# A change to a kernel

A Trainium2 kernel in Tile for eight cores. Each change is traced through the code before it is run; then its result is given, and at the end why.

## The inputs

From the reference program:

~~~python
kernel_name = 'mk_decoder_postln_d1_seqx_r2_0cd444'
~~~

The reference program's inputs, by name, type and shape, before any split over the cores:

~~~text
x: bfloat16 [8, 512, 512]
ctx_1024: bfloat16 [8, 512, 512]
L0_attn_W: bfloat16 [512, 1536]
L0_xattn_Wq: bfloat16 [512, 1024]
L0_xattn_bq: bfloat16 [1024]
L0_xattn_Wk: bfloat16 [512, 1024]
L0_xattn_bk: bfloat16 [1024]
L0_xattn_Wv: bfloat16 [512, 1024]
L0_xattn_bv: bfloat16 [1024]
L0_xattn_Wo: bfloat16 [1024, 512]
L0_xattn_bo: bfloat16 [512]
L0_ffn_cond: bfloat16 [4, 2048, 256]
L0_ffn_mask: bfloat16 [4, 2048]
L0_ffn_W_shared: bfloat16 [512, 512]
L0_ffn_W_expert: bfloat16 [512, 512]
L0_ffn_W_gate: bfloat16 [512, 7]
L0_ffn_bias: bfloat16 [512]
~~~

## The kernel

This version passes the check below.

~~~python
import contextlib
import numpy as np
import concourse.bass as bass
import concourse.tile as tile
from concourse import mybir
from concourse.libnrt import PhysicalAddress, get_dma_mask_from_physical, logical_to_physical_core_id
BF = mybir.dt.bfloat16
F32 = mybir.dt.float32
AF = mybir.ActivationFunctionType
ALU = mybir.AluOpType
PSUM = bass.MemoryType.PSUM
ET = mybir.EngineType
S = 512
D = 512
H = 16
DK = 64
NT = 4
E1 = 7
ALL, NEAR, FAR = (1, 8), (1, 4), (4, 8)
PIECES = (
    ((ALL, 0, 128),),
    ((ALL, 0, 64), (ALL, 64, 128)),
    ((FAR, 0, 32), (NEAR, 0, 128), (FAR, 32, 80), (FAR, 80, 128)),
    (((1, 2), 0, 128), (FAR, 0, 48), ((2, 4), 0, 128), (FAR, 48, 96), (FAR, 96, 128)),
)
RLO = 1e-30
RHI = 1e25
SC1 = float(1.0 / np.sqrt(512.0))
SC2 = float(1.0 / np.sqrt(8.0))
def batch_of(rank):
    return (rank >> 1 & 1) * 4 + (rank >> 2 & 1) * 2 + (rank & 1)
def input_shard_spec():
    return {
        "x": (("core_b", "core_a", "hbm"), None, None),
        "ctx_1024": (("core_b", "core_a", "hbm"), None, None),
        "L0_ffn_W_shared": (("core_a", "core_b", "hbm"), None),
        "L0_ffn_W_expert": (("core_a", "core_b", "hbm"), None),
    }
def kernel(tc, ins, outs):
    nc = tc.nc
    out = outs[0]
    x_d, ctx_d = ins["x"], ins["ctx_1024"]
    nc.scalar.preload_act_table_set("natural_log_exp_and_others")
    with (
        tc.tile_pool(name="cst", bufs=1) as cst,
        tc.tile_pool(name="wk", bufs=2) as wk,
        tc.tile_pool(name="sm", bufs=4) as sm,
        tc.tile_pool(name="ps", bufs=2, space=PSUM) as ps,
        tc.manual_schedule(engines={ET.PE}),
        contextlib.ExitStack() as es_,
    ):
        xT = cst.tile([128, 4, S], BF, name="xT")
        cT = cst.tile([128, 4, S], BF, name="cT")
        xs = cst.tile([128, NT, D], BF, name="xs")
        wvs = cst.tile([128, 4, D], BF, name="wvs")
        wqT = cst.tile([128, 4, 256], BF, name="wqT")
        wkT = cst.tile([128, 4, 128], BF, name="wkT")
        mine = cst.tile([128, 2, 128], BF, name="mine")
        mall = cst.tile([128, 8, 2, 128], BF, name="mall")
        fr = cst.tile([64, 2, D], BF, name="fr")
        fmine = cst.tile([128, 2, 4, 64], BF, name="fmine")
        fall = cst.tile([128, 8, 2, 4, 64], BF, name="fall")
        wq = cst.tile([128, 4, H * DK], BF, name="wq")
        wk_ = cst.tile([128, 4, H * DK], BF, name="wk_")
        wv = cst.tile([128, 4, H * DK], BF, name="wv")
        wo = cst.tile([128, 8, D], BF, name="wo")
        wg = cst.tile([128, 4, 8], BF, name="wg")
        bqk = cst.tile([16, 128], BF, name="bqk")
        bv = cst.tile([128, H * DK], BF, name="bv")
        bo = cst.tile([128, D], BF, name="bo")
        bf_ = cst.tile([128, D], BF, name="bf_")
        def rows(t):
            return t.rearrange("(a p) f -> p a f", p=128)
        es_m = contextlib.ExitStack()
        es_m.enter_context(tc.manual_schedule(engines={ET.Pool, ET.SP, ET.Activation}))
        w_d = ins["L0_attn_W"]
        wr = rows(w_d[:, :])
        wkr_d = rows(ins["L0_xattn_Wk"][:, :])
        nc.sync.dma_start_transpose(out=xT[:], in_=x_d[0])
        for c in (0, 2):
            nc.scalar.dma_start(out=wvs[:, c:c + 2, :], in_=wr[:, c:c + 2, 2 * D:])
        nc.sync.dma_start_transpose(out=cT[:], in_=ctx_d[0])
        pid = nc.sync.partition_id()
        nc.scalar.copy(wk_[0:1, 0, 0:1], xT[0:1, 0, 0:1])
        for j in range(2):
            nc.scalar.dma_start(out=wk_[:, :, j * 256:(j + 1) * 256], in_=wkr_d[:, :, j * 256:(j + 1) * 256])
        wv_d = rows(ins["L0_xattn_Wv"][:, :])
        nc.scalar.dma_start(out=wv[:, :, 0:512], in_=wv_d[:, :, 0:512])
        warm = wk.tile([128, 512], BF, name="ex")
        nc.vector.memset(warm[:], 0.0)
        identf = cst.tile([128, 128], F32, name="identf")
        ident = cst.tile([128, 128], BF, name="ident")
        nc.gpsimd.memset(identf[:], 1.0)
        nc.gpsimd.affine_select(
            out=identf[:], in_=identf[:], compare_op=ALU.is_equal, fill=0.0,
            base=0, pattern=[[-1, 128]], channel_multiplier=1,
        )
        nc.vector.tensor_copy(ident[:], identf[:])
        ones = cst.tile([128, 1], BF, name="ones")
        nc.vector.memset(ones[:], 1.0)
        nc.vector.memset(wg[:, :, E1:], 0.0)
        pad = cst.tile([128, 8], BF, name="pad")
        nc.vector.memset(pad[:], 0.0)
        nc.vector.memset(pad[:, E1:], -1e30)
        eps = cst.tile([128, 1], F32, name="eps")
        nc.vector.memset(eps[:], 1e-5)
        mhalf = cst.tile([128, 1], F32, name="mhalf")
        nc.vector.memset(mhalf[:], -0.5)
        V = cst.tile([128, NT, H, DK + 1], BF, name="V")
        nc.gpsimd.memset(V[:, :, :, DK:DK + 1], 1.0)
        nc.gpsimd.dma_start(out=bqk[0:8, :], in_=ins["L0_xattn_bq"][:].rearrange("(a p) -> a p", p=128))
        nc.gpsimd.dma_start(out=bqk[8:16, :], in_=ins["L0_xattn_bk"][:].rearrange("(a p) -> a p", p=128))
        nc.sync.dma_start_transpose(out=wkT[:], in_=w_d[bass.ds((pid // 2) * 128, 128), D:2 * D])
        nc.sync.dma_start_transpose(out=wqT[:], in_=w_d[bass.ds((pid % 2) * 256, 256), 0:D])
        def after(t):
            nc.gpsimd.memset(t, 0.0)
        for i, t in enumerate((xT, cT, wkT, wqT)):
            nc.gpsimd.tensor_copy(mall[:, 0, 0, i:i + 1], t[:, 0, 0:1])
        cm = es_m.enter_context(tc.collective(replica_groups=[list(range(8))], shared_outs=[mall[:]], sems=1))
        nc.sync.dma_start(out=wv[:, :, 512:], in_=wv_d[:, :, 512:])
        nc.sync.dma_start(out=bv[:], in_=ins["L0_xattn_bv"][:].unsqueeze(0).to_broadcast([128, H * DK]))
        nc.sync.dma_start(out=wk_[:, :, 512:], in_=wkr_d[:, :, 512:])
        vcopy = nc.vector.tensor_copy
        scopy = nc.scalar.copy
        mm = nc.tensor.matmul
        def bank(nm, tag="mm", shape=(128, 512), dt=F32):
            return ps.tile(list(shape), dt, name=nm, tag=tag, bufs=2)
        pw = bank("pw", "sT", (128, 2, 512))[:, 0, :]
        for i in range(10):
            mm(pw, warm[:, 0:128], warm[:], start=True, stop=True)
        gT = cst.tile([128, 4, S], BF, name="gT")
        v = cst.tile([128, NT, D], BF, name="v")
        pvs = [bank("pj", tag) for tag in ("mm", "mm", "ov", "ov")]
        for ch in range(2):
            for t in range(NT):
                for c in (2 * ch, 2 * ch + 1):
                    mm(pvs[t][:], xT[:, c, t * 128:(t + 1) * 128], wvs[:, c, :], start=(c == 0), stop=(c == 3))
        for t in range(NT):
            (vcopy if t % 2 else scopy)(v[:, t, :], pvs[t][:])
        bT = cst.tile([128, 16], F32, name="bT")
        def biases():
            pb = bank("pb", "ov", (128, 16), BF)
            nc.tensor.transpose(pb[:], bqk[:], ident[0:16, 0:16])
            vcopy(bT[:], pb[:])
        pT = cst.tile([128, NT, S], BF, name="pT")
        def product():
            pm = bank("pm", "mm", (128, 2, 128))
            for c in range(2):
                for n in range(4):
                    mm(pm[:, c, :], wqT[:, n, c * 128:(c + 1) * 128], wkT[:, n, :], start=(n == 0), stop=(n == 3))
            vcopy(mine[:], pm[:])
            inc = cm.remote_dma_broadcast_einops(
                mall[:].rearrange("p r c j -> p r (c j)"), mine[:].rearrange("p c j -> p (c j)"),
                remote_sem=cm.sems[0], repeat="R p f -> S p R f")
            after(xs[0:1, 0, 0:1])
            cm.wait_inc(cm.sems[0], inc, acquire=[mall[:]])
            nc.sync.dma_start(out=xs[:], in_=rows(x_d[0]))
            nc.sync.dma_start(out=bo[:], in_=ins["L0_xattn_bo"][:].unsqueeze(0).to_broadcast([128, D]))
            nc.sync.dma_start(out=wq[:], in_=rows(ins["L0_xattn_Wq"][:, :]))
            nc.sync.dma_start(out=fr[:, 0, :], in_=ins["L0_ffn_W_shared"][:, :])
            nc.sync.dma_start(out=fr[:, 1, :], in_=ins["L0_ffn_W_expert"][:, :])
            nc.sync.dma_start(out=wo[:], in_=rows(ins["L0_xattn_Wo"][:, :]))
            nc.sync.dma_start(out=wg[:, :, 0:E1], in_=rows(ins["L0_ffn_W_gate"][:, :]))
            nc.sync.dma_start(out=bf_[:], in_=ins["L0_ffn_bias"][:].unsqueeze(0).to_broadcast([128, D]))
            es_m.close()
        def proj_g(mp):
            pm = bank("pj", "sT", (128, 2, 512))
            for i in range(2):
                m = mp * 2 + i
                for c in range(4):
                    mm(pm[:, i, :], mall[:, 2 * m + c // 2, c % 2, :], xT[:, c, :], start=(c == 0), stop=(c == 3))
            scopy(gT[:, mp * 2, :], pm[:, 0, :])
            vcopy(gT[:, mp * 2 + 1, :], pm[:, 1, :])
        def self_scores(i, kt):
            n = (kt + 1) * 128
            pm = bank("ss", "mm" if i % 2 else "ov")
            for c in range(4):
                mm(pm[:, 0:n], xT[:, c, kt * 128:n], gT[:, c, 0:n], start=(c == 0), stop=(c == 3))
            ex = wk.tile([128, 512], BF, name="ex")
            nc.scalar.activation(ex[:, 0:n], pm[:, 0:n], AF.Exp, scale=SC1)
            nc.vector.scalar_tensor_tensor(
                out=pT[:, kt, 0:n], in0=pm[:, 0:n], scalar=0.0, in1=ex[:, 0:n], op0=ALU.not_equal, op1=ALU.mult)
            nc.gpsimd.affine_select(
                out=pT[:, kt, kt * 128:n], in_=pT[:, kt, kt * 128:n], compare_op=ALU.is_ge, fill=0.0,
                base=0, pattern=[[-1, 128]], channel_multiplier=1)
        def ln_stats(z):
            st = sm.tile([128, 6], F32, name="st")
            nc.vector.bn_stats(st[:], z)
            mv = sm.tile([128, 2], F32, name="mv")
            nc.vector.bn_aggr(mv[:], st[:])
            return mv
        def ln_apply(z, mv, rs, dst):
            nc.vector.tensor_scalar(dst, z, mv[:, 0:1], rs[:], op0=ALU.subtract, op1=ALU.mult)
        def ln_apply_act(z, mv, rs, dst):
            nm = sm.tile([128, 1], F32, name="nm")
            nc.scalar.mul(nm[:], mv[:, 0:1], -1.0)
            nc.scalar.mul(nm[:], nm[:], rs[:])
            nc.scalar.activation(dst, z, AF.Identity, bias=nm[:], scale=rs[:])
        def rstd_act(mv):
            rs = sm.tile([128, 1], F32, name="rs")
            nc.scalar.activation(rs[:], mv[:, 1:2], AF.Ln, bias=eps[:])
            nc.scalar.activation(rs[:], rs[:], AF.Exp, scale=-0.5)
            return rs
        def layernorm(z, dst, act=False, app=None):
            mv = ln_stats(z)
            if act:
                ln_apply(z, mv, rstd_act(mv), dst)
                return
            rs = sm.tile([128, 1], F32, name="rs")
            nc.vector.tensor_scalar(rs[:], mv[:, 1:2], 1e-5, None, op0=ALU.add)
            nc.gpsimd.tensor_tensor(rs[:], rs[:], mhalf[:], op=ALU.pow)
            if app is None:
                ln_apply(z, mv, rs, dst)
            else:
                app.tensor_scalar(dst, z, mv[:, 0:1], rs[:], op0=ALU.subtract, op1=ALU.mult)
        def transpose_rows(src, dst, tag, copy):
            pt = bank("pt", tag, (128, 4, 128), BF)
            for c in range(4):
                nc.tensor.transpose(pt[:, c, :], src[:, c * 128:(c + 1) * 128], ident[:])
            if copy is None:
                scopy(dst[:, 0:2, :], pt[:, 0:2, :])
                vcopy(dst[:, 2:4, :], pt[:, 2:4, :])
            else:
                copy(dst, pt[:])
        st_ = {}
        RL = cst.tile([128, NT + NT * H], F32, name="RL")
        x1 = cst.tile([128, NT, D], BF, name="x1")
        x1b = cst.tile([128, NT, D], BF, name="x1b")
        x1T = cst.tile([128, 4, S], BF, name="x1T")
        KT = cst.tile([128, 8, S], BF, name="KT")
        QT = cst.tile([128, 8, S], BF, name="QT")
        def projT(dst, w, src, jp, boff, part=None, cut=(0, S), pm=None, evac=True):
            if pm is None:
                pm = st_.pop(("T", boff, jp), None) or bank("pj", "sT", (128, 2, 512))
            if part == 0:
                st_["T", boff, jp] = pm
            both = range(2) if part is None else (part,)
            lo, hi = cut
            for i in both:
                j = jp * 2 + i
                for c in range(4):
                    mm(pm[:, i, lo:hi], w[:, c, j * 128:(j + 1) * 128], src[:, c, lo:hi], start=(c == 0), stop=(c == 3))
            if evac is not True:
                evac()
            for i in both:
                j = jp * 2 + i
                nc.scalar.activation(dst[:, j, :], pm[:, i, :], AF.Identity, bias=bT[:, boff + j:boff + j + 1])
        def projV(t, part=None, cs=range(4)):
            if part != 1 and cs[0] == 0:
                st_["V", t] = bank("pj", "sT", (128, 2, 512))
            pm = st_["V", t]
            for h in range(2) if part is None else (part,):
                for c in cs:
                    mm(pm[:, h, :], cT[:, c, t * 128:(t + 1) * 128], wv[:, c, h * 512:(h + 1) * 512], start=(c == 0), stop=(c == 3))
            if part != 0 and cs[-1] == 3:
                nc.vector.tensor_tensor(
                    V[:, t, :, 0:DK], pm[:].rearrange("p b (h d) -> p (b h) d", d=DK),
                    bv[:].rearrange("p (h d) -> p h d", d=DK), op=ALU.add)
        def self_mm(t):
            po = bank("po", "mm")
            pl = bank("pl", "ov", (128, 1))
            for kt in range(t, NT):
                blk = pT[:, kt, t * 128:(t + 1) * 128]
                mm(po[:], blk, v[:, kt, :], start=(kt == t), stop=(kt == NT - 1))
                mm(pl[:], blk, ones[:], start=(kt == t), stop=(kt == NT - 1))
            return po, pl
        def bn(z):
            st = sm.tile([128, 6], F32, name="st")
            nc.vector.bn_stats(st[:], z[:])
            return st
        def ln_aggr(st):
            mv = sm.tile([128, 2], F32, name="mv")
            nc.vector.bn_aggr(mv[:], st[:])
            return mv
        def self_rl(t, pl):
            rl = RL[:, t:t + 1]
            nc.vector.reciprocal(rl, pl[:])
            return rl
        def self_z(t, po, pl):
            return self_zz(t, po, self_rl(t, pl))
        def self_zz(t, po, rl):
            z = wk.tile([128, 512], F32, name="z0", bufs=4)
            nc.vector.scalar_tensor_tensor(out=z[:], in0=po[:], scalar=rl, in1=xs[:, t, :], op0=ALU.mult, op1=ALU.add)
            return z
        def add_bo(t):
            nc.gpsimd.tensor_tensor(x1b[:, t, :], x1[:, t, :], bo[:], op=ALU.add)
        def tr1(t):
            transpose_rows(x1[:, t, :], x1T[:, :, t * 128:(t + 1) * 128], "mm" if t else "ov", scopy)
        gath = cst.tile([128, NT, 8, D], BF, name="gath")
        def ffn_weights_t():
            pt = bank("pt", "ov", (128, 2, 4, 64), BF)
            for i in range(2):
                for c in range(4):
                    nc.tensor.transpose(pt[:, i, c, :], fr[:, i, c * 128:(c + 1) * 128], ident[0:64, 0:64])
            vcopy(fmine[:], pt[:])
        projT(KT, wk_, cT, 0, 8, evac=biases)
        projT(KT, wk_, cT, 1, 8)
        product()
        projV(0)
        projV(1)
        proj_g(0)
        projV(2)
        proj_g(1)
        projT(KT, wk_, cT, 2, 8, 0)
        for i, kt in enumerate((3, 2, 1, 0)):
            self_scores(i, kt)
        projT(KT, wk_, cT, 2, 8, 1)
        def mmQ(j, lo, hi):
            if ("Q", j) not in st_:
                st_["Q", j] = bank("pj", "sT", (128, 2, 512))[:, 0, :] if j == 0 else bank("pq", "ov" if j == 3 else "mm")[:]
            pm = st_["Q", j]
            for c in range(4):
                mm(pm[:, lo:hi], wq[:, c, j * 128:(j + 1) * 128], x1T[:, c, lo:hi], start=(c == 0), stop=(c == 3))
        def evacQ(j, act=False):
            pm = st_.pop(("Q", j))
            b = bT[:, j:j + 1]
            if act:
                nc.scalar.activation(QT[:, j, :], pm, AF.Identity, bias=b)
            else:
                nc.vector.tensor_scalar(QT[:, j, :], pm, b, None, op0=ALU.add)
        def projQ1(j):
            mmQ(j, 0, S)
            evacQ(j)
        with tc.manual_schedule(engines={ET.Pool, ET.DVE, ET.Activation}):
            p3 = self_mm(3)
            z3 = self_z(3, *p3)
            p2 = self_mm(2)
            rl2 = self_rl(2, p2[1])
            st3 = bn(z3)
            projT(KT, wk_, cT, 3, 8, 0)
            z2 = self_zz(2, p2[0], rl2)
            mv3 = ln_aggr(st3)
            rs3 = rstd_act(mv3)
            nc.gpsimd.tensor_scalar(x1[:, 3, :], z3[:], mv3[:, 0:1], rs3[:], op0=ALU.subtract, op1=ALU.mult)
            p1 = self_mm(1)
            rl1 = self_rl(1, p1[1])
            st2 = bn(z2)
            projT(KT, wk_, cT, 3, 8, 1)
            z1 = self_zz(1, p1[0], rl1)
            mv2 = ln_aggr(st2)
            nm2 = sm.tile([128, 1], F32, name="nm")
            rs2 = rstd_act(mv2)
            nc.scalar.mul(nm2[:], mv2[:, 0:1], -1.0)
            nc.scalar.mul(nm2[:], nm2[:], rs2[:])
            st1 = bn(z1)
            p0 = self_mm(0)
            mv1 = ln_aggr(st1)
            rs1 = sm.tile([128, 1], F32, name="rs")
            nc.scalar.activation(rs1[:], mv1[:, 1:2], AF.Ln, bias=eps[:])
            nc.scalar.activation(x1[:, 2, :], z2[:], AF.Identity, bias=nm2[:], scale=rs2[:])
            nc.scalar.activation(rs1[:], rs1[:], AF.Exp, scale=-0.5)
            z0 = self_z(0, *p0)
            st0 = bn(z0)
            ln_apply(z1[:], mv1, rs1, x1[:, 1, :])
            mv0 = ln_aggr(st0)
            projV(3, 0)
            tr1(3)
            projV(3, 1, (0,))
            tr1(2)
            rs0 = sm.tile([128, 1], F32, name="rs")
            nc.scalar.activation(rs0[:], mv0[:, 1:2], AF.Ln, bias=eps[:])
            projV(3, 1, (1, 2))
            tr1(1)
            nc.scalar.activation(rs0[:], rs0[:], AF.Exp, scale=-0.5)
            ln_apply(z0[:], mv0, rs0, x1[:, 0, :])
            for t in range(NT):
                add_bo(t)
            projV(3, 1, (3,))
            mmQ(0, 256, S)
            mmQ(1, 256, S)
            mmQ(0, 128, 256)
            tr1(0)
            mmQ(1, 128, 256)
            mmQ(2, 128, S)
            for j in range(3):
                mmQ(j, 0, 128)
                evacQ(j, j == 0)
            mmQ(3, 128, S)
            ffn_weights_t()
        x2 = cst.tile([128, NT, D], BF, name="x2")
        yo = cst.tile([128, NT, D], BF, name="yo")
        sums = cst.tile([128, 8, NT + NT * H], F32, name="sums")
        nc.gpsimd.tensor_copy(sums[:, 0, 0:1], x1b[:, 0, 0:1])
        for t in range(NT):
            nc.gpsimd.tensor_copy(gath[:, t, 0, 0:1], x1b[:, t, 0:1])
        cc = es_.enter_context(tc.collective(
            replica_groups=[list(range(8))], shared_outs=[gath[:], sums[:], fall[:]], sems=2 + sum(map(len, PIECES))))
        inc = cc.remote_dma_broadcast_einops(
            fall[:].rearrange("p r s c j -> p r (s c j)"), fmine[:].rearrange("p s c j -> p (s c j)"),
            remote_sem=cc.sems[1], repeat="R p f -> S p R f")
        cc.wait_inc(cc.sems[1], inc, acquire=[fall[:]])
        def scores(qt, g):
            qs = slice(qt * 128, (qt + 1) * 128)
            ts = [bank("sT", "sT", (128, 2, NT, 128)) for _ in range(2)]
            pts = []
            for jj in range(2):
                j = g * 2 + jj
                for kt in range(NT):
                    for a in range(2):
                        pa = slice(a * 64, a * 64 + 64)
                        mm(ts[jj][:, a, kt, :], KT[pa, j, kt * 128:(kt + 1) * 128], QT[pa, j, qs], start=True, stop=True)
                p2 = wk.tile([128, 2, NT, 128], BF, name="pT2", bufs=4)
                nc.scalar.activation(p2[:], ts[jj][:], AF.Exp, scale=SC2)
                pts.append(p2)
            st_[qt, g] = pts
        def pv(qt, g):
            pts = st_.pop((qt, g))
            po = bank("po4", "ov", (128, 4, DK + 1))
            for jj in range(2):
                j = g * 2 + jj
                for a in range(2):
                    for kt in range(NT):
                        mm(po[:, jj * 2 + a, :], pts[jj][:, a, kt, :], V[:, kt, 2 * j + a, :], start=(kt == 0), stop=(kt == NT - 1))
            norm_heads(qt, g, po)
        def norm_heads(qt, g, po):
            i = NT + (qt * 4 + g) * 4
            rl = RL[:, i:i + 4]
            nc.vector.reciprocal(rl, po[:, :, DK])
            on = wk.tile([128, 4, DK], BF, name="on")
            nc.vector.tensor_tensor(on[:], po[:, :, 0:DK], rl.unsqueeze(2).to_broadcast([128, 4, DK]), op=ALU.mult)
            st_["on", qt, g] = on
        def otr(qt, g, copy=None):
            on = st_.pop(("on", qt, g))
            pt = bank("pt2", "ov", (128, 2, 128), BF)
            for i in range(2):
                nc.tensor.transpose(pt[:, i, :], on[:, 2 * i:2 * i + 2, :].rearrange("p a d -> p (a d)"), ident[:])
            oT = wk.tile([128, 2, 128], BF, name="oT")
            (copy or vcopy)(oT[:], pt[:])
            st_["oT", qt, g] = oT
        def wom(qt, g, resid=False):
            if g == 0:
                st_["zo", qt] = bank("zo")
                if resid:
                    mm(st_["zo", qt][:], ident[:], x1b[:, qt, :], start=True, stop=False)
            for i in range(2):
                wom_i(qt, g, i, g == 0 and not resid)
        def wom_i(qt, g, i, first=False):
            oT = st_["oT", qt, g]
            mm(st_["zo", qt][:], oT[:, i, :], wo[:, g * 2 + i, :], start=(first and i == 0), stop=(g == 3 and i == 1))
        def ln2(qt, resid=False):
            zo = st_.pop(("zo", qt))
            if resid:
                layernorm(zo[:], x2[:, qt, :])
            else:
                z = wk.tile([128, 512], F32, name="z")
                nc.vector.tensor_tensor(z[:], zo[:], x1b[:, qt, :], op=ALU.add)
                layernorm(z[:], x2[:, qt, :])
                x2b = wk.tile([128, 512], BF, name="x2b")
                nc.gpsimd.tensor_tensor(x2b[:], x2[:, qt, :], bf_[:], op=ALU.add)
                st_["x2b", qt] = x2b
        def ffn_t(qt, copy=vcopy):
            x2T = wk.tile([128, 4, 128], BF, name="x2T")
            transpose_rows(x2[:, qt, :], x2T[:], "mm", copy)
            return x2T
        def gate_mm(x2T, tag="ov"):
            pg = bank("pg", tag, (128, 8))
            mm(pg[:], ident[:], pad[:], start=True, stop=False)
            for c in range(4):
                mm(pg[:], x2T[:, c, :], wg[:, c, :], start=False, stop=(c == 3))
            return pg
        def gate_top(pg):
            return gate_exp(gate_max(pg))
        def gate_max(pg):
            g8 = sm.tile([128, 8], F32, name="g8")
            nc.vector.max(g8[:], pg[:])
            return g8
        def gate_exp(g8):
            ng = sm.tile([128, 1], F32, name="ng")
            nc.vector.tensor_scalar(ng[:], g8[:, 0:1], -1.0, None, op0=ALU.mult)
            e2 = sm.tile([128, 2], F32, name="e2")
            es = sm.tile([128, 1], F32, name="es")
            nc.scalar.activation(e2[:], g8[:, 0:2], AF.Exp, bias=ng[:], accum_out=es[:])
            return e2, es
        def gate_w(e2, es):
            return gate_sum(e2, gate_recip(es))
        def gate_recip(es):
            er = sm.tile([128, 1], F32, name="er")
            nc.vector.reciprocal(er[:], es[:])
            return er
        def gate_sum(e2, er):
            w2 = sm.tile([128, 2], F32, name="w2")
            ws = sm.tile([128, 1], F32, name="ws")
            nc.vector.tensor_scalar(w2[:], e2[:], er[:], None, op0=ALU.mult, op1=ALU.add, accum_out=ws[:])
            return ws
        def lin(p, x2T, w, first=True):
            for c in range(4):
                mm(p[:], x2T[:, c, :], w[:, :, c, :], start=(c == 0 and first), stop=(c == 3))
        def residual(p, qt):
            mm(p[:], ident[:], bf_[:], start=True, stop=False)
            mm(p[:], ident[:], x2[:, qt, :], start=False, stop=False)
        def moe(pex, ws, z1):
            z3 = wk.tile([128, 512], F32, name="z3")
            nc.vector.scalar_tensor_tensor(out=z3[:], in0=pex[:], scalar=ws[:], in1=z1[:], op0=ALU.mult, op1=ALU.add)
            return z3
        def ffn_a(qt):
            st_["x2T", qt] = ffn_t(qt, scopy)
        def ffn_b(qt):
            x2T = st_["x2T", qt]
            pg = gate_mm(x2T)
            psh = bank("psh")
            lin(psh, x2T, fall[:, :, 0])
            ws = gate_w(*gate_top(pg))
            z1 = wk.tile([128, 512], F32, name="z1")
            nc.vector.tensor_tensor(z1[:], psh[:], st_.pop(("x2b", qt))[:], op=ALU.add)
            st_["z1", qt] = (z1, ws)
        def ffn_c(qt):
            pex = bank("pex")
            lin(pex, st_.pop(("x2T", qt)), fall[:, :, 1])
            z1, ws = st_.pop(("z1", qt))
            st_["z3", qt] = moe(pex, ws, z1)
        def ffn_d(qt):
            layernorm(st_.pop(("z3", qt))[:], yo[:, qt, :], app=nc.gpsimd)
        def put(qt):
            nc.sync.dma_start(out=out[:, qt * 128:(qt + 1) * 128, :].rearrange("b p f -> p b f"), in_=gath[:, qt])
        def deliver(qt, eng2=None):
            lo = 2 + sum(map(len, PIECES[:qt]))
            recv = cc.sems[lo:lo + len(PIECES[qt])]
            eng2 = eng2 or nc.sync
            engines = [ET.Pool, ET.SP] + ([ET.Activation] if eng2 is nc.scalar else [])
            for arm in tc.SwitchCoreId(engines, n=256):
                node = int(arm) // 128
                rank = arm.logical % 8
                phys = [logical_to_physical_core_id(arm.logical - rank + r, node, trn_type="TRN2") for r in range(8)]
                masks = [get_dma_mask_from_physical(p, phys[0]) for p in phys]
                dst = PhysicalAddress.from_phys(phys[0])
                if rank:
                    bt = batch_of(rank)
                    for sem, ((lb, hb), a, b) in zip(recv, PIECES[qt]):
                        if lb <= bt < hb:
                            cc.remote_dma(
                                gath[a:b, qt, bt, :], yo[a:b, qt, :], remote_sem=sem,
                                pid=dst.pnc, routing_id=dst.rid, dma_engine_mask=masks[rank])
                    continue
                eng2.dma_start(out=out[0, qt * 128:(qt + 1) * 128, :], in_=yo[:, qt, :])
                for sem, ((lb, hb), a, b) in zip(recv, PIECES[qt]):
                    inc = sum(masks[r].bit_count() for r in range(8) if lb <= batch_of(r) < hb)
                    cc.wait_inc(sem, inc, acquire=[gath[a:b, qt, lb:hb]])
                for i, ((lb, hb), a, b) in enumerate(PIECES[qt]):
                    (nc.sync if i % 2 == 0 else eng2).dma_start(
                        out=out[lb:hb, qt * 128 + a:qt * 128 + b, :].rearrange("b p f -> p b f"),
                        in_=gath[a:b, qt, lb:hb])
        N = NT * 4
        def step(f, i):
            if 0 <= i < N:
                f(*divmod(i, 4))
        def check():
            recv = cc.sems[0]
            inc = cc.remote_dma_broadcast_einops(sums[:], RL[:], remote_sem=recv, repeat="R p f -> S p R f")
            cc.wait_inc(recv, inc, acquire=[sums[:]])
        def verdict_1():
            ok = wk.tile([128, 8, NT + NT * H], BF, name="pT2", bufs=4)
            nc.vector.tensor_scalar(ok[:], sums[:], RHI, None, op0=ALU.is_lt)
            return ok
        def verdict_2(ok):
            nc.vector.scalar_tensor_tensor(
                out=ok[:], in0=sums[:], scalar=RLO, in1=ok[:], op0=ALU.is_gt, op1=ALU.mult)
        def verdict_3(ok):
            good = sm.tile([128, 1], BF, name="good")
            nc.vector.tensor_reduce(good[:], ok[:], axis=mybir.AxisListType.XY, op=ALU.min)
            pf = bank("pf", "ov", (1, 1))
            mm(pf[:], good[:], ones[:], start=True, stop=True)
            return pf
        def verdict_4(pf):
            bad = sm.tile([1, 1], mybir.dt.int32, name="bad")
            nc.vector.tensor_scalar(bad[:], pf[:], -1.0, 128.0, op0=ALU.mult, op1=ALU.add)
            return bad
        es_.enter_context(tc.manual_schedule(engines={ET.SP}))
        for b in range(N - 1):
            step(scores, b)
            if b == 0:
                mmQ(3, 0, 128)
                evacQ(3)
            for j in ((4,), (5, 6), (7,))[b] if b < 3 else ():
                projQ1(j)
            i = b - 3
            step(wom, i)
            step(otr, b - 2)
            step(pv, b - 1)
            if i >= 0 and i % 4 == 3:
                ln2(i // 4)
            for lag, f in ((8, ffn_a), (9, ffn_b), (10, ffn_c)):
                i = b - lag
                if i in (0, 4):
                    f(i // 4)
            if b == 10:
                ffn_d(0)
                deliver(0)
        halves = (slice(0, 256), slice(256, 512))
        with tc.manual_schedule(engines={ET.DVE, ET.Activation}):
            scores(3, 3)
            wom(3, 0, True)
            otr(3, 1)
            pv(3, 2)
            xT2 = ffn_t(2, scopy)
            pv(3, 3)
            check()
            otr(3, 2, scopy)
            wom_i(3, 1, 0)
            pg2 = gate_mm(xT2, "sT")
            wom_i(3, 1, 1)
            z31 = st_.pop(("z3", 1))
            st1 = sm.tile([128, 2, 6], F32, name="st2")
            nc.vector.bn_stats(st1[:, 0, :], z31[:, halves[0]])
            otr(3, 3)
            nc.vector.bn_stats(st1[:, 1, :], z31[:, halves[1]])
            g8 = gate_max(pg2)
            mv1 = ln_aggr(st1)
            nm1 = sm.tile([128, 1], F32, name="nm")
            nc.gpsimd.tensor_scalar(nm1[:], mv1[:, 0:1], -1.0, None, op0=ALU.mult)
            rs1 = rstd_act(mv1)
            g2 = gate_exp(g8)
            nc.scalar.activation(nm1[:], nm1[:], AF.Copy, scale=rs1[:])
            nc.gpsimd.tensor_scalar(
                yo[:, 1, halves[1]], z31[:, halves[1]], mv1[:, 0:1], rs1[:], op0=ALU.subtract, op1=ALU.mult)
            wom(3, 2)
            wom(3, 3)
            zo = st_.pop(("zo", 3))
            st = sm.tile([128, 6], F32, name="st")
            nc.vector.bn_stats(st[:], zo[:])
            er2 = gate_recip(g2[1])
            mv = ln_aggr(st)
            ws2 = gate_sum(g2[0], er2)
            ok = verdict_1()
            rs = rstd_act(mv)
            nc.scalar.activation(yo[:, 1, halves[0]], z31[:, halves[0]], AF.Identity, bias=nm1[:], scale=rs1[:])
            deliver(1)
            psh2 = bank("psh2", "sT")
            mm(psh2[:], ident[:], st_.pop(("x2b", 2))[:], start=True, stop=False)
            lin(psh2, xT2, fall[:, :, 0], False)
            pex2 = bank("pex2", "sT")
            lin(pex2, xT2, fall[:, :, 1])
            z12 = wk.tile([128, 512], F32, name="z1")
            scopy(z12[:], psh2[:])
            xT3 = wk.tile([128, 4, 128], BF, name="x2T")
            psh3 = bank("psh3", "sT")
            for h, hs in enumerate(halves):
                ln_apply(zo[:, hs], mv, rs, x2[:, 3, hs])
                pt = bank("pt", "mm", (128, 2, 128), BF)
                for i in range(2):
                    nc.tensor.transpose(pt[:, i, :], x2[:, 3, (2 * h + i) * 128:(2 * h + i + 1) * 128], ident[:])
                scopy(xT3[:, 2 * h:2 * h + 2, :], pt[:])
            residual(psh3, 3)
            z32 = moe(pex2, ws2, z12)
            pg3 = gate_mm(xT3)
            lin(psh3, xT3, fall[:, :, 0], False)
            st2 = sm.tile([128, 6], F32, name="st")
            nc.vector.bn_stats(st2[:], z32[:])
            g8 = gate_max(pg3)
            mv2 = ln_aggr(st2)
            rs2 = rstd_act(mv2)
            g3 = gate_exp(g8)
            verdict_2(ok)
            ln_apply(z32[:], mv2, rs2, yo[:, 2, :])
            ws3 = gate_w(*g3)
            z13 = wk.tile([128, 512], F32, name="z1")
            scopy(z13[:, halves[0]], psh3[:, halves[0]])
            scopy(z13[:, halves[1]], psh3[:, halves[1]])
            deliver(2)
            z33 = wk.tile([128, 512], F32, name="z3")
            st4 = sm.tile([128, 2, 6], F32, name="st2")
            for h, hs in enumerate(halves):
                pex3 = bank("pex3", "mm", (128, 256))
                for c in range(4):
                    mm(pex3[:], xT3[:, c, :], fall[:, 4 * h:4 * h + 4, 1, c, :], start=(c == 0), stop=(c == 3))
                nc.vector.scalar_tensor_tensor(
                    out=z33[:, hs], in0=pex3[:], scalar=ws3[:], in1=z13[:, hs], op0=ALU.mult, op1=ALU.add)
            for h, hs in enumerate(halves):
                nc.vector.bn_stats(st4[:, h, :], z33[:, hs])
            mv3 = ln_aggr(st4)
            pf = verdict_3(ok)
            rs3 = rstd_act(mv3)
            ln_apply(z33[:], mv3, rs3, yo[:, 3, :])
            bad_t = verdict_4(pf)
        deliver(3, nc.scalar)
        bad = nc.values_load(bad_t[0:1, 0:1], min_val=0, max_val=128)
        es_.close()
        def slow_self(t):
            pm = bank("s0", "sT", (128, 2, 512))
            for c in range(4):
                mm(pm[:, 0, :], gT[:, c, t * 128:(t + 1) * 128], xT[:, c, :], start=(c == 0), stop=(c == 3))
            s = wk.tile([128, 512], F32, name="z")
            nc.scalar.activation(s[:], pm[:, 0, :], AF.Copy, scale=SC1)
            keep = wk.tile([128, 512], F32, name="z1")
            nc.vector.tensor_scalar(keep[:], s[:], 0.0, None, op0=ALU.not_equal)
            nc.gpsimd.affine_select(
                out=keep[:], in_=keep[:], compare_op=ALU.is_ge, fill=0.0,
                base=-t * 128, pattern=[[1, 512]], channel_multiplier=-1)
            nc.vector.tensor_tensor(s[:], s[:], keep[:], op=ALU.mult)
            nc.vector.tensor_scalar(keep[:], keep[:], -1.0, 9e15, op0=ALU.add, op1=ALU.mult)
            nc.vector.tensor_tensor(s[:], s[:], keep[:], op=ALU.add)
            nm = sm.tile([128, 1], F32, name="ng")
            nc.vector.tensor_reduce(nm[:], s[:], axis=mybir.AxisListType.X, op=ALU.max)
            nc.vector.tensor_scalar(nm[:], nm[:], -1.0, None, op0=ALU.mult)
            p = wk.tile([128, 512], BF, name="ex")
            nc.scalar.activation(p[:], s[:], AF.Exp, bias=nm[:])
            pT_ = wk.tile([128, 4, 128], BF, name="x2T")
            transpose_rows(p[:], pT_[:], "ov", vcopy)
            po = bank("po", "mm")
            pl = bank("pl", "ov", (128, 1))
            for kt in range(NT):
                mm(po[:], pT_[:, kt, :], v[:, kt, :], start=(kt == 0), stop=(kt == NT - 1))
                mm(pl[:], pT_[:, kt, :], ones[:], start=(kt == 0), stop=(kt == NT - 1))
            rl = RL[:, t:t + 1]
            nc.vector.reciprocal(rl, pl[:])
            z = wk.tile([128, 512], F32, name="z3")
            nc.vector.scalar_tensor_tensor(out=z[:], in0=po[:], scalar=rl, in1=xs[:, t, :], op0=ALU.mult, op1=ALU.add)
            layernorm(z[:], x1[:, t, :])
            add_bo(t)
            tr1(t)
        def slow_pv(qt, g):
            qs = slice(qt * 128, (qt + 1) * 128)
            po = bank("po4", "ov", (128, 4, DK + 1))
            for jj in range(2):
                j = g * 2 + jj
                for a in range(2):
                    pa = slice(a * 64, a * 64 + 64)
                    pm = bank("s0", "sT", (128, 2, 512))
                    mm(pm[:, 0, :], QT[pa, j, qs], KT[pa, j, :], start=True, stop=True)
                    nm = sm.tile([128, 1], F32, name="ng")
                    nc.vector.tensor_reduce(nm[:], pm[:, 0, :], axis=mybir.AxisListType.X, op=ALU.max)
                    nc.vector.tensor_scalar(nm[:], nm[:], -SC2, None, op0=ALU.mult)
                    p = wk.tile([128, 512], BF, name="ex")
                    nc.scalar.activation(p[:], pm[:, 0, :], AF.Exp, bias=nm[:], scale=SC2)
                    pT_ = wk.tile([128, 4, 128], BF, name="x2T")
                    transpose_rows(p[:], pT_[:], "ov", vcopy)
                    for kt in range(NT):
                        mm(po[:, jj * 2 + a, :], pT_[:, kt, :], V[:, kt, 2 * j + a, :], start=(kt == 0), stop=(kt == NT - 1))
            norm_heads(qt, g, po)
        with tc.If(bad > 0):
            for t in range(NT):
                slow_self(t)
            for j in range(8):
                projQ1(j)
            for qt in range(NT):
                for g in range(4):
                    slow_pv(qt, g)
                    otr(qt, g)
                    wom(qt, g)
                ln2(qt)
                ffn_a(qt)
                ffn_b(qt)
                ffn_c(qt)
                ffn_d(qt)
            with tc.collective(replica_groups=[list(range(8))], shared_outs=[gath[:]], sems=1) as cc2:
                for qt in range(NT):
                    inc = cc2.remote_dma_broadcast_einops(
                        gath[:, qt], yo[:, qt, :], remote_sem=cc2.sems[0], repeat="R p f -> S p R f")
                cc2.wait_inc(cc2.sems[0], NT * inc, acquire=[gath[:]])
                for qt in range(NT):
                    swap = wk.tile([128, 2, D], BF, name="swap")
                    nc.vector.tensor_copy(swap[:], gath[:, qt, 2:4])
                    nc.vector.tensor_copy(gath[:, qt, 2:4], gath[:, qt, 4:6])
                    nc.vector.tensor_copy(gath[:, qt, 4:6], swap[:])
                    put(qt)
~~~

## The check

Each version is built for the chip and then run in the instruction-level simulator with its race detector on. The run must end, and the outputs must be finite and agree with the reference within bounds. A version can fail by a data race, a semaphore race, a deadlock, NaN or inf, wrong values, a read of memory that it has not written, or a refusal by the build. The simulator fills memory that was never written with NaN and refuses most reads of bytes that still belong to an earlier tile. Tile gives a tile its slot at its first write; tiles of one tag take their slots in the order in which the code first writes them, while other ready work may be reordered; a deadlock over slots is found when the kernel is built.

## Change 1, to the kernel above

~~~diff
--- before.py
+++ after.py
@@ -57,7 +57,6 @@
         wkT = cst.tile([128, 4, 128], BF, name="wkT")
         mine = cst.tile([128, 2, 128], BF, name="mine")
         mall = cst.tile([128, 8, 2, 128], BF, name="mall")
-        fr = cst.tile([64, 2, D], BF, name="fr")
         fmine = cst.tile([128, 2, 4, 64], BF, name="fmine")
         fall = cst.tile([128, 8, 2, 4, 64], BF, name="fall")
         wq = cst.tile([128, 4, H * DK], BF, name="wq")
@@ -114,10 +113,12 @@
         nc.sync.dma_start_transpose(out=wqT[:], in_=w_d[bass.ds((pid % 2) * 256, 256), 0:D])
         def after(t):
             nc.gpsimd.memset(t, 0.0)
-        for i, t in enumerate((xT, cT, wkT, wqT)):
+        for i, t in enumerate((xT, cT, wkT, wqT, fmine[:, 0], fmine[:, 1])):
             nc.gpsimd.tensor_copy(mall[:, 0, 0, i:i + 1], t[:, 0, 0:1])
         cm = es_m.enter_context(tc.collective(replica_groups=[list(range(8))], shared_outs=[mall[:]], sems=1))
         nc.sync.dma_start(out=wv[:, :, 512:], in_=wv_d[:, :, 512:])
+        for i, nm in enumerate(("L0_ffn_W_shared", "L0_ffn_W_expert")):
+            nc.sync.dma_start_transpose(out=fmine[:, i], in_=ins[nm][:, :])
         nc.sync.dma_start(out=bv[:], in_=ins["L0_xattn_bv"][:].unsqueeze(0).to_broadcast([128, H * DK]))
         nc.sync.dma_start(out=wk_[:, :, 512:], in_=wkr_d[:, :, 512:])
         vcopy = nc.vector.tensor_copy
@@ -157,8 +158,6 @@
             nc.sync.dma_start(out=xs[:], in_=rows(x_d[0]))
             nc.sync.dma_start(out=bo[:], in_=ins["L0_xattn_bo"][:].unsqueeze(0).to_broadcast([128, D]))
             nc.sync.dma_start(out=wq[:], in_=rows(ins["L0_xattn_Wq"][:, :]))
-            nc.sync.dma_start(out=fr[:, 0, :], in_=ins["L0_ffn_W_shared"][:, :])
-            nc.sync.dma_start(out=fr[:, 1, :], in_=ins["L0_ffn_W_expert"][:, :])
             nc.sync.dma_start(out=wo[:], in_=rows(ins["L0_xattn_Wo"][:, :]))
             nc.sync.dma_start(out=wg[:, :, 0:E1], in_=rows(ins["L0_ffn_W_gate"][:, :]))
             nc.sync.dma_start(out=bf_[:], in_=ins["L0_ffn_bias"][:].unsqueeze(0).to_broadcast([128, D]))
@@ -287,12 +286,6 @@
         def tr1(t):
             transpose_rows(x1[:, t, :], x1T[:, :, t * 128:(t + 1) * 128], "mm" if t else "ov", scopy)
         gath = cst.tile([128, NT, 8, D], BF, name="gath")
-        def ffn_weights_t():
-            pt = bank("pt", "ov", (128, 2, 4, 64), BF)
-            for i in range(2):
-                for c in range(4):
-                    nc.tensor.transpose(pt[:, i, c, :], fr[:, i, c * 128:(c + 1) * 128], ident[0:64, 0:64])
-            vcopy(fmine[:], pt[:])
         projT(KT, wk_, cT, 0, 8, evac=biases)
         projT(KT, wk_, cT, 1, 8)
         product()
@@ -376,7 +369,6 @@
                 mmQ(j, 0, 128)
                 evacQ(j, j == 0)
             mmQ(3, 128, S)
-            ffn_weights_t()
         x2 = cst.tile([128, NT, D], BF, name="x2")
         yo = cst.tile([128, NT, D], BF, name="yo")
         sums = cst.tile([128, 8, NT + NT * H], F32, name="sums")
~~~

### Trace

1. The diff, hunk by hunk.
   - Hunk 1 removes `fr`, a `cst` tile [64, 2, 512] BF (2 KiB per partition).
   - Hunk 2 extends the Pool loop over `(xT, cT, wkT, wqT)` with `fmine[:, 0]` and `fmine[:, 1]`, writing `mall[:, 0, 0, 4:6]`. After the collective `cm` is entered, it adds two `nc.sync.dma_start_transpose` into `fmine[:, i]`.
   - Hunk 3 removes the two `fr` loads from `product()`.
   - Hunk 4 removes `ffn_weights_t`, a PSUM tile of tag "ov", eight PE transposes and a DVE copy into `fmine`.
   - Hunk 5 removes its call after `mmQ(3, 128, S)`.

2. Removal of `fr`. Its readers were the `nc.tensor.transpose(pt[:, i, c, :], fr[:, i, ...], ident[0:64, 0:64])` lines, and its writers were the two loads. All of these go in the same diff. The two names `L0_ffn_W_shared` and `L0_ffn_W_expert` are now read in hunk 2 through `ins[nm][:, :]`. No dangling use of `fr` remains, and SBUF use falls by 2 KiB per partition. Closed.

3. Does the DMA transpose give the same layout? Before, for i and c, PE transposed `fr[0:64, i, c*128:(c+1)*128]`, giving `fmine[p, i, c, j] = W[j, c*128 + p]`. Now a source of [64, 512] goes to `fmine[:, i]`, which is [128, 4, 64]. The passing code uses this form for `wkT`: a source of [128, 512] goes to [128, 4, 128], and `product()` contracts `wkT[:, n, :]` over p for block n, so `wkT[p, n, j] = w[j, n*128 + p]`. With 64 rows the map is the same as the old one.
   The Trainium skill's DMA page asks for a 2-byte dtype, an SBUF destination, a partition dimension that is a multiple of 16, and 32-byte alignment. The dtype is BF, 64 and 128 are multiples of 16, and `fmine[:, 1]` starts 4*64*2 = 512 bytes into its row. The issuer is SP, which is HWDGE. Closed on layout and legality.

4. The Pool loop, run by hand. For i = 0, `mall[:, 0, 0, 0:1] <- xT[:, 0, 0:1]`; i = 1 reads `cT`, i = 2 `wkT`, i = 3 `wqT`. Each of these four has an earlier `nc.sync.dma_start_transpose(out=...)` in the text, so the copy waits for that DMA.
   For i = 4, t = `fmine[:, 0]` of shape [128, 4, 64], and `t[:, 0, 0:1]` is [128, 1], namely `fmine[:, 0, 0, 0:1]`. For i = 5 it is `fmine[:, 1, 0, 0:1]`. The shapes are legal, SBUF to SBUF on Pool. Columns 4 and 5 lie inside mall's last dimension of 128.

5. Question: who wrote `fmine[:, 0, 0, 0:1]` before that read? Up to the loop the code names `fmine` only at `fmine = cst.tile([128, 2, 4, 64], BF, name="fmine")`, which writes nothing. The memsets before the loop cover `warm`, `identf`, `ones`, `wg`, `pad`, `eps`, `mhalf` and `V[..., DK:DK+1]`. None touches `fmine`. The new writer, `nc.sync.dma_start_transpose(out=fmine[:, i], in_=ins[nm][:, :])`, stands three statements later: after the loop, after `cm = es_m.enter_context(...)`, and after the load of `wv[:, :, 512:]`. The old writer, `vcopy(fmine[:], pt[:])`, was later still and is gone. So the read has no preceding write.

6. Could reordering put the DMA ahead of the copy? Dependencies are recorded in the order of the traced instructions. A read followed by a write of the same bytes is a write-after-read, so the transpose must wait for the Pool copy, not the reverse. In addition, `es_m` holds `tc.manual_schedule(engines={ET.Pool, ET.SP, ET.Activation})`, which covers both engines here. No order lets the copy see the transposed weights. On any schedule the copies for i = 4 and 5 read bytes of a tile that has not been written, indeed one whose slot is only assigned at its first write.

7. Does the value matter, since `mall` is later overwritten? The broadcast in `product()` fills all of `mall[:]`, and `cm.wait_inc(cm.sems[0], inc, acquire=[mall[:]])` comes before `proj_g`. The copied elements would therefore not reach a result. The fault does not need them to: the unwritten read itself counts, and it happens before any broadcast.

8. What the two copies were meant to order. For the first four tiles the copy into the shared `mall` makes the collective depend on those transposes having completed. For `fmine` the pair runs the wrong way: the transposes are issued inside the open collective, and nothing printed makes `remote_dma_broadcast_einops` for `mall` wait for them. The Trainium skill's page on hangs warns that crossbar transposes overlapping remote writes into and out of the same core can hang the DMA rings. The overview of automatic ordering says transposes are serialised against remote-DMA sends, which covers this core's own send. A peer's arriving write is not shown to be covered. This is a possible second fault, met later.

9. Transposes against each other. All six, namely `xT`, `cT`, `wkT`, `wqT` and the two `fmine` halves, are issued from SP. That is one stream, so the two-stream corruption does not arise. Closed.

10. Removal of the PE block. It took one slot of tag "ov" (bufs=2) after `mmQ(3, 128, S)` wrote `pq` in "ov". The next "ov" user is now `po4` in `pv`. `pq` for j = 3 is finished by `mmQ(3, 0, 128)` and `evacQ(3)` at b == 0, while `pv` first runs at b == 1. One fewer tile in the rotation creates no circular wait. Closed.

11. The later reader, `fall` from `fmine` in `cc`, comes after the new transposes in program order, so its read has a writer. Closed.

12. Weighing. The layout, operand rules, space and PSUM rotation close. Step 5 does not: two Pool copies read `fmine` ahead of its only writer, on every schedule and near the start of the kernel. The transpose-against-remote-write exposure in step 8 is only possible, and later. How the builder treats a read of a tile without a slot is not printed; it could surface as a build refusal or a slot cycle. The direct description, though, is a read of memory that was never written.

Verdict before the run: it reads memory that it has not written, or goes out of bounds (chance of passing: 4 in 100).

### Result

The version read memory that it had not written, or went out of bounds.

~~~text
concourse.bass_interp.WorkerFailure: Worker process crashed during simulation: 1 (exit code 1), 2 (exit code 1), 3 (exit code 1), 4 (exit code 1), 5 (exit code 1), 6 (exit code 1), 7 (exit code 1), 8 (exit code 1)
Worker 1 raised RuntimeError: Attempt to read data for sbuf tensor fmine_117 (id: 14) accessed memory that's uninitialized
(The other workers' errors are in this exception's `raised`, and on stderr.)
~~~

## Trying a fix

Step 5 found this fault: `fmine_117` in the message is the tile `fmine`, which the Pool copies at i = 4 and 5 read before either transpose writes it. The repair puts both transposes ahead of that loop, which also closes the exposure of step 8.

~~~diff
--- before.py
+++ after.py
@@ -112,4 +112,6 @@
         nc.sync.dma_start_transpose(out=wkT[:], in_=w_d[bass.ds((pid // 2) * 128, 128), D:2 * D])
         nc.sync.dma_start_transpose(out=wqT[:], in_=w_d[bass.ds((pid % 2) * 256, 256), 0:D])
+        for i, nm in enumerate(("L0_ffn_W_shared", "L0_ffn_W_expert")):
+            nc.sync.dma_start_transpose(out=fmine[:, i], in_=ins[nm][:, :])
         def after(t):
             nc.gpsimd.memset(t, 0.0)
@@ -118,6 +120,4 @@
         cm = es_m.enter_context(tc.collective(replica_groups=[list(range(8))], shared_outs=[mall[:]], sems=1))
         nc.sync.dma_start(out=wv[:, :, 512:], in_=wv_d[:, :, 512:])
-        for i, nm in enumerate(("L0_ffn_W_shared", "L0_ffn_W_expert")):
-            nc.sync.dma_start_transpose(out=fmine[:, i], in_=ins[nm][:, :])
         nc.sync.dma_start(out=bv[:], in_=ins["L0_xattn_bv"][:].unsqueeze(0).to_broadcast([128, H * DK]))
         nc.sync.dma_start(out=wk_[:, :, 512:], in_=wkr_d[:, :, 512:])
~~~

Both halves of `fmine` now have a writer before the Pool copies, and those copies write `mall`, so the collective over `mall` opens only after all six transposes. No tile is added, and the layout matches the form used for `wkT`. The remaining risks are the 64-row source of the transpose, which no passing line has used, and the changed rotation of tag "ov"; both look sound, so a pass is likely. Chance of passing: 90 in 100.

The patched version passed the check.

The run confirms that `fmine` has a writer before the Pool copies; the 64-row source and the "ov" rotation raised no failure. That the move "also closes the exposure of step 8" follows from the order of the code, not from the run, and the patched version was not run on a chip. The patch cures the fault and keeps every part of the change. In exchange, the opening of the collective now waits for the two new transposes too.

## Why change 1 failed

Tracing order decides this: a read traced ahead of the tile's first write has no writer to wait for, and the later write waits for the read instead. Before the change each tile named in the Pool loop had its transpose above it.

The unwritten values alone would harm no chip result, because the broadcast overwrites all of `mall[:]` before `proj_g` reads it. What was missing is the order of the two new transposes before the collective's remote traffic, which the copies were added to give; whether a peer's arriving write could close a cycle was not run, so harm on a chip is unclear.

The trace in hindsight. Step 5 decided it, and step 6 rightly excludes a reordering that would rescue the copies. The result settles step 12's doubt about how the fault would surface: the program was built, and each of the eight workers failed in simulation. Step 8's second exposure, arriving remote writes beside the two new transposes, rested on inference and was not run. The patched version does not have it in that form, since its copies into `mall` wait for both transposes before the collective is entered.

To carry over. When a dummy copy is extended to order a new DMA before a collective, check that the DMA is traced above the copy; below it, the dependency reverses, and the copy reads unwritten bytes, or older ones where the tile was written before, and orders nothing after the DMA.
